# A change to a kernel

A Trainium2 kernel in raw Bass. Each change is traced through the code before it is run; then its result is given, and at the end why.

## The inputs

From the reference program:

~~~python
kernel_name = 'mk_gnn_resnorm_d2_gnn_r8_9c9253'
~~~

The reference program's inputs, by name, type and shape:

~~~text
x: float32 [2500, 256]
src: int32 [82500]
dst: int32 [82500]
edge_attr_3: float32 [82500, 3]
edge_attr_64: float32 [82500, 64]
edge_attr_8: float32 [82500, 8]
edge_weight: float32 [82500]
L0_gnn_fc_w1: float32 [8, 64]
L0_gnn_fc_w2: float32 [64, 320]
L0_gnn_lin_w0: float32 [64, 64]
L0_gnn_lin_w1: float32 [64, 64]
L1_gnn_Wq: float32 [256, 256]
L1_gnn_bq: float32 [256]
L1_gnn_Wk: float32 [256, 256]
L1_gnn_bk: float32 [256]
L1_gnn_Wv: float32 [256, 256]
L1_gnn_bv: float32 [256]
L1_gnn_We: float32 [64, 32]
L1_gnn_be: float32 [32]
L1_gnn_Wo: float32 [256, 256]
L1_gnn_bo: float32 [256]
L1_gnn_ln1_g: float32 [256]
L1_gnn_ln1_b: float32 [256]
L1_gnn_ln2_g: float32 [256]
L1_gnn_ln2_b: float32 [256]
L1_gnn_W1: float32 [256, 1024]
L1_gnn_b1: float32 [1024]
L1_gnn_W2: float32 [1024, 256]
L1_gnn_b2: float32 [256]
L1_gnn_alpha: float32 [1]
L1_gnn_beta: float32 [1]
~~~

## The kernel

This version passes the check below. Parts that the changes do not touch are left out, as marked.

~~~python
from contextlib import ExitStack
import numpy as np
import concourse.bass as bass
from concourse import mybir
F32 = mybir.dt.float32
BF16 = mybir.dt.bfloat16
I32 = mybir.dt.int32
ALU = mybir.AluOpType
ACT = mybir.ActivationFunctionType
AX = mybir.AxisListType
P = 128
NODES = 2500
EDGES = 82500
MUL = 64
D = 4 * MUL
HEADS = 8
DH = D // HEADS
ED = 64
NB = 8
NH = 64
NPATH = 5
# ... lines 22 to 24 left out
WINDOWS = -(-NODES // P)
CHUNKS = 4
SUPER = CHUNKS * P
BLOCKS = P // HEADS
COLS = -(-(-(-EDGES // P)) // BLOCKS) * BLOCKS
GROUPS = COLS // BLOCKS
BLOCK_EDGES = GROUPS * P
SUPERS = COLS // CHUNKS
EDGES_PAD = COLS * P
NODES_PAD = WINDOWS * P
SPAN = 32
IDLE = WINDOWS
TURN = 4
TABLE = -(-(SUPERS * WINDOWS + 2 * TURN) // 512) * 512
MAX_TURNS = TABLE // TURN - 2
FAR = 4096.0
NEG = -1.0e30
# ... lines 42 to 44 left out
def step_of(nc, eng, code_row, i):
    code = eng.value_load(code_row[0:1, bass.ds(i, 1)], min_val=0, max_val=(SUPERS - 1) * SPAN + IDLE)
    sc = nc.s_assert_within(eng.snap(code // SPAN), 0, SUPERS - 1,
                            skip_runtime_bounds_check_because="a step's code holds a super-chunk's number")
    w = nc.s_assert_within(eng.snap(code % SPAN), 0, IDLE,
                           skip_runtime_bounds_check_because="a step's code holds a window's number")
    return sc, w
def one_hots(dve, g, out, sc, w):
    nodes = g.iota_node[:, bass.ds(w * P, P)].rearrange("p (a n) -> p a n", a=1).broadcast_to([P, CHUNKS, P])
    receivers = g.rec[:, bass.ds(sc * CHUNKS, CHUNKS), 0:1].broadcast_to([P, CHUNKS, P])
    return dve.tensor_tensor(out, nodes, receivers, ALU.is_equal)
def stage_tables(nc, g):
    with ExitStack() as ctx:
        def sb(name, shape, dt=F32):
            return ctx.enter_context(nc.sbuf_tensor(name, shape, dt))
# ... lines 60 to 75 left out
        after = sb("after", [P, 2])
# ... lines 77 to 91 left out
        ps_t = ctx.enter_context(nc.psum_tensor("ps_t", [P, 2, 512], F32))
        ps_n = ctx.enter_context(nc.psum_tensor("ps_n", [P, 512], F32))
        ps_c = ctx.enter_context(nc.psum_tensor("ps_c", [1, 2, 512], F32))
# ... lines 95 to 106 left out
        t_pe = ctx.enter_context(nc.semaphore("t_pe"))
# ... lines 108 to 160 left out
        def _(pe):
# ... lines 162 to 178 left out
            with pe.Fori(0, blocks) as b:
# ... lines 180 to 184 left out
                mm.then_inc(t_made, 1)
        @block.vector
        def _(dve):
            done = [0]
            def then(ins):
                done[0] += 1
                ins.then_inc(t_dve, 1)
# ... lines 192 to 207 left out
            dve.tensor_reduce(length[:], vec2[:], AX.X, ALU.add).then_inc(t_len, 1)
# ... lines 209 to 239 left out
            then(dve.tensor_scalar(g.turns[:], total_i[:], TURN.bit_length() - 1, None, ALU.arith_shift_right))
            then(dve.tensor_scalar(step_blocks[:], total_i[:], 9, None, ALU.arith_shift_right))
            then(dve.tensor_copy(blocks_f[:], step_blocks[:]))
            then(dve.tensor_scalar(blocks_f[:], blocks_f[:], 1.0, float(TABLE // 512), ALU.add, ALU.min))
# ... lines 244 to 247 left out
            dve.tensor_scalar(g.starts[:, 3:], ps_n[0:1, P:P + SUPERS - 3], float(TURN), None, ALU.add)
            blocks = dve.value_load(step_blocks[0:1, 0:1], min_val=1, max_val=TABLE // 512)
            with dve.Fori(0, blocks) as b:
                steps = iota_step[:, bass.ds(b * 512, 512)]
                for c in range(2):
                    dve.tensor_scalar(from_first[:, c, :], steps, first[:, c:c + 1], None, ALU.is_ge).then_inc(t_from, 1)
                    dve.wait_ge(t_from, b * 2 + c + 1)
                    ins = dve.scalar_tensor_tensor(member[:, c, :], steps, after[:, c:c + 1], from_first[:, c, :],
                                                   ALU.is_lt, ALU.mult)
                ins.then_inc(t_mem, 1)
                dve.wait_ge(t_made, b + 1)
                dve.tensor_tensor(code_t[:], ps_c[:, 1, :], iota_step[0:1, bass.ds(b * 512, 512)],
                                  ALU.mult).then_inc(t_code, 1)
                dve.wait_ge(t_code, b * 3 + 1)
                dve.scalar_tensor_tensor(code_t[:], ps_c[:, 0, :], float(IDLE), code_t[:], ALU.add,
                                         ALU.add).then_inc(t_code, 1)
                dve.wait_ge(t_code, b * 3 + 2)
                dve.tensor_copy(g.code[:, bass.ds(b * 512, 512)], code_t[:]).then_inc(t_code, 1)
                dve.wait_ge(t_code, b * 3 + 3)
            dve.wait_ge(t_act, 1)
            then(dve.tensor_scalar(length[:], length[:], 1e-9, None, ALU.add))
            then(dve.reciprocal(inv_len[:], length[:]))
            for j in range(3):
                dve.scalar_tensor_tensor(g.rec[:, :, 1 + j], vec[:, :, j], float(np.sqrt(3.0)), inv_len[:],
                                         ALU.mult, ALU.mult)
            dve.wait_ge(t_w, 16 * 2 * (1 + NPATH))
            dve.tensor_scalar(g.w1[:], g.w1[:], 1.0 / float(np.sqrt(NB)), None, ALU.mult)
            out = 1.0 / (np.sqrt(NH) * AVG_NEIGH * np.sqrt(MUL))
            r2, r3 = 1.0 / np.sqrt(2.0), 1.0 / np.sqrt(3.0)
            for path, scale in enumerate((r2, r3 * r2, r3, r3 * r2, r3)):
                cols = g.w2[:, :, path * MUL:(path + 1) * MUL]
                dve.tensor_scalar(cols, cols, float(out * scale), None, ALU.mult)
def stage_messages(nc, g):
    with ExitStack() as ctx:
        def sb(name, shape, dt=F32):
            return ctx.enter_context(nc.sbuf_tensor(name, shape, dt))
        emb = sb("emb", [P, 2, SUPER // 2])
        hid = sb("hid", [2 * NH, 2, SUPER // 2])
        idx = sb("idx", [P, TURN, CHUNKS], I32)
        feat = sb("feat", [P, TURN, CHUNKS, 2, 4, MUL])
# ... lines 288 to 301 stand in the diff
        m_idx = ctx.enter_context(nc.semaphore("m_idx"))
        m_ask = ctx.enter_context(nc.semaphore("m_ask"))
        m_reca = ctx.enter_context(nc.semaphore("m_reca"))
        m_vsh = ctx.enter_context(nc.semaphore("m_vsh"))
# ... lines 306 to 324 stand in the diff
            load(1, 1)
            with sp.Fori(0, turns) as t:
                for u in range(TURN):
                    load(t * TURN + u + 2, u + 2)
        @block.gpsimd
        def _(pool):
# ... lines 331 to 337 stand in the diff
                for c in range(CHUNKS):
                    pool.indirect_dma_start(
# ... lines 340 to 361 stand in the diff
            def prepare(i, u, landed):
# ... lines 363 to 373 stand in the diff
                                             scale=rec_a[:, u % 2, c, 1 + j:2 + j])
                ins.then_inc(m_vsh, 1)
            prepare(0, 0, 16 * CHUNKS)
            with act.Fori(0, turns) as t:
                for u in range(1, TURN + 1):
                    prepare(t * TURN + u, u, (t + 1 + u // TURN) * (16 * CHUNKS))
# ... lines 380 to 481 stand in the diff
            return ctx.enter_context(nc.sbuf_tensor(name, shape, dt))
        w_qkv = sb("w_qkv", [P, 2, 3 * D])
        b_row = sb("b_row", [P, 3 * D])
        gain = sb("gain", [P, 2])
        shift = sb("shift", [P, 2])
# ... lines 487 to 502 left out
        ps_a = ctx.enter_context(nc.psum_tensor("ps_a2", [P, 512], F32))
        ps_u = ctx.enter_context(nc.psum_tensor("ps_u", [P, 512], F32))
        ps_n = ctx.enter_context(nc.psum_tensor("ps_n2", [P, 512], F32))
        ps_q = ctx.enter_context(nc.psum_tensor("ps_q", [P, 512], F32))
        ps_kv = ctx.enter_context(nc.psum_tensor("ps_kv", [P, 512], F32))
# ... lines 508 to 529 left out
        def _(sp):
# ... lines 531 to 539 left out
            with sp.Fori(0, WINDOWS // 2) as t:
                for u in range(2):
# ... lines 542 to 545 left out
                    rows = bass.ds(w * P, P)
                    sp.dma_start(g.k_rows[rows, :], kv[:, u, 0:D]).then_inc(p_st[u], 16)
                    sp.dma_start(g.v_rows[rows, :], kv[:, u, D:2 * D]).then_inc(p_st[u], 16)
# ... lines 549 to 552 left out
        def _(act):
            act.sem_inc(p_kv, 1)
            act.sem_inc(p_turn, 1)
            for u in range(2):
                act.sem_inc(p_st[u], 32)
# ... lines 558 to 561 left out
            def sums_out(w):
                act.wait_ge(p_turn, w + 2)
                act.activation(agg_t[:].rearrange("p a b -> p (a b)"), ps_a[:, 0:D], ACT.Copy).then_inc(p_aggt, 1)
# ... lines 565 to 573 left out
            with act.Fori(0, WINDOWS // 2) as t:
                for u in range(2):
# ... lines 576 to 578 left out
                    for k in range(2):
                        ins = act.activation(xn_t[:, k, :], ps_n[:, k * P:(k + 1) * P], ACT.Identity,
                                             bias=shift[:, k:k + 1], scale=gain[:, k:k + 1])
                    ins.then_inc(p_xnt, 1)
# ... lines 583 to 669 left out
def stage_scores(nc, g):
    with ExitStack() as ctx:
        def sb(name, shape, dt=F32):
            return ctx.enter_context(nc.sbuf_tensor(name, shape, dt))
# ... lines 674 to 677 left out
        hot = sb("hot3", [P, 2, CHUNKS, P], BF16)
# ... lines 679 to 683 left out
        part = sb("part", [P, 2, CHUNKS, HEADS])
        ps_t = ctx.enter_context(nc.psum_tensor("ps_t3", [P, 2, 2, SUPER], BF16))
        ps_e = ctx.enter_context(nc.psum_tensor("ps_e", [P, 2, 512], F32))
        ps_x = ctx.enter_context(nc.psum_tensor("ps_x", [P, 2, CHUNKS, D], F32))
# ... lines 688 to 710 left out
        def _(sp):
# ... lines 712 to 715 left out
            with sp.Fori(0, turns) as t:
                for u in range(TURN):
# ... lines 718 to 720 left out
                    sp.dma_start(ef[0:ED, u % 2, :], g.ef_t[:, bass.ds(sc * SUPER, SUPER)]).then_inc(ef_landed[u % 2], 16)
        @block.gpsimd
        def _(pool):
            pool.memset(g.score[:], 0.0).then_inc(c_zero, 1)
            pool.sem_inc(c_sum, TURN)
            def gather(s, u):
                pool.tensor_copy(idx[:, u, :], g.src_i[:, bass.ds(s * CHUNKS, CHUNKS)]).then_inc(c_idx, 1)
                pool.wait_ge(c_idx, s + 1)
                pool.sem_inc(c_ask, 1)
# ... lines 730 to 734 left out
            def landed(u, count):
                pool.wait_ge(key_landed[u], count)
                pool.sem_inc(c_land, 1)
# ... lines 738 to 741 left out
            with pool.Fori(1, SUPERS // TURN) as t:
                for u in range(TURN):
# ... lines 744 to 746 left out
                    pool.sem_inc(c_ask, 1)
# ... lines 748 to 751 left out
        def _(act):
            turns = act.value_load(g.turns[0:1, 0:1], min_val=0, max_val=MAX_TURNS)
            act.sem_inc(c_mul, 2)
            def make_hots(i, u):
                sc, w = step_of(nc, act, g.code, i)
# ... lines 757 to 759 left out
                for c in range(CHUNKS):
                    ins = act.activation(away[:, c, :], g.iota_node[:, bass.ds(w * P, P)], ACT.Abs,
                                         bias=rec_a[:, u % 2, c:c + 1], scale=-1.0)
                ins.then_inc(c_away, 1)
                act.wait_ge(c_away, i + 1)
                act.activation(hot[:, u % 2], away[:], ACT.Relu, bias=g.ones[:, 0:1], scale=-1.0).then_inc(c_hot, 1)
# ... lines 766 to 774 left out
        def _(pe):
            pe.wait_ge(c_w, 32)
            pe.wait_ge(c_id, 2)
            turns = pe.value_load(g.turns[0:1, 0:1], min_val=0, max_val=MAX_TURNS)
            with pe.Fori(0, turns) as t:
                for u in range(TURN):
                    i = t * TURN + u
                    _sc, w = step_of(nc, pe, g.code, i)
                    pe.wait_ge(c_hot, i + 1)
                    for c in range(CHUNKS):
                        mm = pe.transpose(ps_t[:, u % 2, 0, c * P:(c + 1) * P], hot[:, u % 2, c, :], ident_b[:])
                    mm.then_inc(c_turn, 1)
                    pe.wait_ge(ef_landed[u % 2], t * (16 * TURN // 2) + 16 * (u // 2 + 1))
                    pe.wait_ge(c_mul, i + 1)
                    for c in range(CHUNKS):
                        mm = pe.matmul(ps_e[:, u % 2, c * DH:(c + 1) * DH], ef[:, u % 2, c * P:(c + 1) * P], w_e[:],
                                       start=True, stop=True, skip_group_check=True)
                    mm.then_inc(c_eps, 1)
                    pe.wait_ge(c_hott, i + 1)
                    for c in range(CHUNKS):
                        for n in range(3):
                            mm = pe.matmul(ps_x[:, u % 2, c, :], hot_t[:, u % 2, c * P:(c + 1) * P],
                                           g.q3[:, bass.ds(w, 1), n, :].rearrange("p a d -> p (a d)"),
                                           start=(n == 0), stop=(n == 2), skip_group_check=True)
                    mm.then_inc(c_qx, 1)
        @block.vector
        def _(dve):
            dve.sem_inc(c_add, 1)
            dve.sem_inc(c_red, 1)
            dve.memset(ef[ED:ED + 1], 1.0).then_inc(c_id, 1)
            dve.tensor_copy(ident_b[:], g.ident[:]).then_inc(c_id, 1)
            dve.memset(part[:], 0.0).then_inc(c_add, 1)
            dve.wait_ge(c_zero, 1)
            turns = dve.value_load(g.turns[0:1, 0:1], min_val=0, max_val=MAX_TURNS)
            def add_part(i, u, sc):
                mine = g.score[:, bass.ds(sc * CHUNKS, CHUNKS), :]
                dve.wait_ge(c_add, i + 2)
                dve.wait_ge(c_red, i + 1)
                dve.tensor_tensor(mine, mine, part[:, (u + 1) % 2], ALU.add).then_inc(c_add, 1)
            with dve.Fori(0, turns) as t:
                for u in range(TURN):
                    i = t * TURN + u
                    if u == 0:
                        sc, _w = step_of(nc, dve, g.code, i)
                    dve.wait_ge(c_land, sc + 1)
                    dve.wait_ge(c_eps, i + 3)
                    slot = nc.s_assert_within(dve.snap(sc % TURN), 0, TURN - 1,
                                              skip_runtime_bounds_check_because="a remainder of TURN")
                    rows = key[:, bass.ds(slot, 1)].rearrange("p a c h d -> p (a c) h d")
                    k = k_edge[:, u % 2]
                    edge_part = ps_e[:, u % 2, 0:CHUNKS * DH].rearrange("p (c h d) -> p c h d", c=CHUNKS, h=1)
# ... lines 826 to 832 stand in the diff
                    dve.wait_ge(c_sum, i + 1 + TURN)
                    dve.wait_ge(c_qx, i + 1)
                    flat = k.rearrange("p c h d -> p (c h d)")
                    dve.tensor_tensor(flat, flat, ps_x[:, u % 2].rearrange("p c d -> p (c d)"),
# ... lines 837 to 843 stand in the diff
        def sb(name, shape, dt=F32):
            return ctx.enter_context(nc.sbuf_tensor(name, shape, dt))
        best = sb("best", [P, WINDOWS + 1, HEADS])
        hot = sb("hot4", [P, CHUNKS, P])
        hot_t = sb("hot_t4", [P, CHUNKS, P])
# ... lines 849 to 853 left out
        ps_m = ctx.enter_context(nc.psum_tensor("ps_m", [P, HEADS, P], F32))
        ps_h = ctx.enter_context(nc.psum_tensor("ps_h4", [P, CHUNKS, P], F32))
        ps_b = ctx.enter_context(nc.psum_tensor("ps_b", [P, CHUNKS, HEADS], F32))
# ... lines 857 to 868 left out
        def _(sp):
            sp.dma_start(g.dst_r[:], bass.AP(g.dst_row.tensor, 0, [[BLOCK_EDGES, BLOCKS], [0, HEADS],
# ... lines 871 to 873 left out
        def _(pe):
            steps = pe.value_load(g.apart_steps[0:1, 0:1], min_val=1, max_val=TABLE)
            with pe.Fori(0, steps) as i:
                pe.wait_ge(a_most, i + 1)
                for h in range(HEADS):
                    mm = pe.transpose(ps_m[:, h, :], most[:, h, :], g.ident[:])
                mm.then_inc(a_turn, 1)
            with pe.Fori(0, steps) as i:
                _sc, w = step_of(nc, pe, g.code, i)
                pe.wait_ge(a_hot, i + 1)
                for c in range(CHUNKS):
                    mm = pe.transpose(ps_h[:, c, :], hot[:, c, :], g.ident[:])
                mm.then_inc(a_hott, 1)
                pe.wait_ge(a_out, i + 1)
                for c in range(CHUNKS):
                    mm = pe.matmul(ps_b[:, c, :], hot_t[:, c, :],
                                   best[:, bass.ds(w, 1), :].rearrange("p a h -> p (a h)"), start=True, stop=True,
                                   skip_group_check=True)
                mm.then_inc(a_max, 1)
        @block.vector
        def _(dve):
            LINKS = 5 + 3 * CHUNKS - 2
            dve.memset(best[:], NEG)
            dve.tensor_tensor(g.score[:], g.score[:],
                              g.ew[:].rearrange("p (c h) -> p c h", h=1).broadcast_to([P, COLS, HEADS]),
                              ALU.mult).then_inc(a_start, 1)
            dve.wait_ge(a_start, 1)
            steps = dve.value_load(g.apart_steps[0:1, 0:1], min_val=1, max_val=TABLE)
            with dve.Fori(0, steps) as i:
                link = [i * LINKS]
                def then(ins):
                    link[0] = link[0] + 1
                    ins.then_inc(a_link, 1)
                    dve.wait_ge(a_link, link[0])
                sc, w = step_of(nc, dve, g.code, i)
# ... lines 909 to 911 left out
                for c in range(CHUNKS):
                    out = most if c == 0 else mine
                    at = hot[:, c:c + 1, :].broadcast_to([P, HEADS, P])
                    score = s[:, c, :].rearrange("p (h a) -> p h a", a=1).broadcast_to([P, HEADS, P])
                    then(dve.tensor_tensor(out[:], at, score, ALU.mult))
                    ins = dve.tensor_tensor(out[:], out[:], outside[:, c:c + 1, :].broadcast_to([P, HEADS, P]),
# ... lines 918 to 924 left out
                rows = best[:, bass.ds(w, 1), :].rearrange("p a h -> p (a h)")
                then(dve.tensor_tensor(rows, rows, step_best[:], ALU.max))
            with dve.Fori(0, steps) as i:
                sc, w = step_of(nc, dve, g.code, i)
                one_hots(dve, g, hot[:], sc, w).then_inc(a_hot, 1)
# ... lines 930 to 933 left out
                dve.scalar_tensor_tensor(there, ps_b[:], g.unsorted[:], there, ALU.mult, ALU.add).then_inc(a_link2, 1)
                dve.wait_ge(a_link2, i + 1)
def stage_softmax(nc, g):
    with ExitStack() as ctx:
        def sb(name, shape, dt=F32):
            return ctx.enter_context(nc.sbuf_tensor(name, shape, dt))
        row = sb("row", [P, BLOCK_EDGES])
# ... lines 941 to 949 left out
        ps_r = ctx.enter_context(nc.psum_tensor("ps_r", [P, 4, 512], F32))
        ps_e = ctx.enter_context(nc.psum_tensor("ps_e4", [P, 512], F32))
        x_ew = ctx.enter_context(nc.semaphore("x_ew"))
        x_turn = ctx.enter_context(nc.semaphore("x_turn"))
# ... lines 954 to 960 left out
        GB = 4
# ... lines 962 to 1001 left out
        def _(dve):
# ... lines 1003 to 1043 left out
            for n in range(NG):
                part = slice(n * GB * P, min((n + 1) * GB, GROUPS) * P)
                dve.scalar_tensor_tensor(row[:, part], top[:, part], g.sorted[:], row[:, part], ALU.mult,
                                         ALU.add).then_inc(x_dve, 1)
# ... lines 1048 to 1053 left out
def stage_values(nc, g):
    with ExitStack() as ctx:
        def sb(name, shape, dt=F32):
            return ctx.enter_context(nc.sbuf_tensor(name, shape, dt))
        idx = sb("idx5", [P, TURN, CHUNKS], I32)
        val = sb("val", [P, TURN, CHUNKS, HEADS, DH])
        hot = sb("hot5", [P, 2, CHUNKS, P])
        msg = sb("msg5", [P, 2, CHUNKS, D + HEADS])
        ps_a = ctx.enter_context(nc.psum_tensor("ps_a5", [P, 2, 512], F32))
# ... lines 1063 to 1074 left out
        def _(sp):
# ... lines 1076 to 1082 left out
            for tile, b, n in ((g.b_o, g.bo, D), (g.b_2, g.b2, D), (g.alpha_s, g.alpha, 1), (g.beta_s, g.beta, 1)):
                sp.dma_start(tile[:], b.rearrange("(a d) -> a d", a=1).broadcast_to([P, n])).then_inc(v_ahead, 16)
# ... lines 1085 to 1093 left out
        def _(pool):
            pool.sem_inc(v_msg, TURN)
            def gather(u, count):
                pool.wait_ge(v_idx[u], count)
                pool.sem_inc(v_ask, 1)
# ... lines 1099 to 1103 left out
            def landed(u, count):
                pool.wait_ge(val_landed[u], count)
                pool.sem_inc(v_land, 1)
            for u in range(TURN):
                gather(u, 16)
                if u > 0:
                    landed(u - 1, 16 * CHUNKS)
            with pool.Fori(1, SUPERS // TURN) as t:
                for u in range(TURN):
                    steps = pool.value_load(g.starts[0:1, bass.ds(t * TURN + u, 1)], min_val=TURN,
                                            max_val=TABLE + TURN)
                    pool.wait_ge(v_msg, steps)
                    pool.sem_inc(v_ask, 1)
                    gather(u, (t + 1) * 16)
                    landed((u - 1) % TURN, t * (16 * CHUNKS) if u == 0 else (t + 1) * (16 * CHUNKS))
            landed(TURN - 1, 16 * CHUNKS * (SUPERS // TURN))
        @block.tensor
        def _(pe):
            turns = pe.value_load(g.turns[0:1, 0:1], min_val=0, max_val=MAX_TURNS)
            pe.wait_ge(v_clear, 1)
            with pe.Fori(0, turns) as t:
                for u in range(TURN):
# ... lines 1126 to 1128 left out
                    for c in range(CHUNKS):
                        mm = pe.matmul(ps_a[:, u % 2, 0:D + HEADS], hot[:, u % 2, c, :], msg[:, u % 2, c, :],
                                       start=(c == 0), stop=(c == CHUNKS - 1))
                    mm.then_inc(v_sum, 1)
        @block.vector
        def _(dve):
            dve.sem_inc(v_sum, 2)
            dve.sem_inc(v_acc, 1)
            dve.memset(ps_a[:], 0.0).then_inc(v_clear, 1)
            dve.wait_ge(v_clear, 1)
            turns = dve.value_load(g.turns[0:1, 0:1], min_val=0, max_val=MAX_TURNS)
            def add_sums(i, u, w):
                dve.wait_ge(v_sum, i + 2)
                dve.wait_ge(v_acc, i + 1)
                dve.tensor_tensor(g.acc[:, bass.ds(w, 1), :], g.acc[:, bass.ds(w, 1), :],
                                  ps_a[:, (u + 1) % 2:(u + 1) % 2 + 1, 0:D + HEADS], ALU.add).then_inc(v_acc, 1)
            with dve.Fori(0, turns) as t:
                for u in range(TURN):
# ... lines 1147 to 1153 stand in the diff
                    one_hots(dve, g, hot[:, u % 2], sc, w)
                    dve.wait_ge(v_p, i + 1)
                    dve.wait_ge(v_land, sc + 1)
                    slot = nc.s_assert_within(dve.snap(sc % TURN), 0, TURN - 1,
                                              skip_runtime_bounds_check_because="a remainder of TURN")
                    rows = val[:, bass.ds(slot, 1)].rearrange("p a c h d -> p (a c) h d")
                    p = m[:, :, D:].rearrange("p c (h d) -> p c h d", d=1).broadcast_to([P, CHUNKS, HEADS, DH])
                    dve.tensor_tensor(m[:, :, 0:D].rearrange("p c (h d) -> p c h d", h=HEADS), rows, p,
# ... lines 1162 to 1168 stand in the diff
    HALF = FT // 2
    with ExitStack() as ctx:
        def sb(name, shape, dt=F32):
            return ctx.enter_context(nc.sbuf_tensor(name, shape, dt))
        den = sb("den", [P, HEADS])
        att = sb("att", [P, D])
# ... lines 1175 to 1188 left out
        ps_a = ctx.enter_context(nc.psum_tensor("ps_a6", [P, 512], F32))
        ps_o = ctx.enter_context(nc.psum_tensor("ps_o", [P, 512], F32))
        ps_n = ctx.enter_context(nc.psum_tensor("ps_n6", [P, 512], F32))
        ps_f = ctx.enter_context(nc.psum_tensor("ps_f", [P, FT, P], F32))
        ps_y = ctx.enter_context(nc.psum_tensor("ps_y", [P, 512], F32))
# ... lines 1194 to 1223 left out
        def _(act):
            def attention_out(w):
                act.wait_ge(o_turn, w + 1)
                act.activation(att_t[:].rearrange("p a b -> p (a b)"), ps_a[:, 0:D], ACT.Copy).then_inc(o_attt, 1)
            def normed_out(w):
                act.wait_ge(o_turn2, w + 1)
                for k in range(2):
                    ins = act.activation(xn_t[:, k, :], ps_n[:, k * P:(k + 1) * P], ACT.Identity,
                                         bias=g.ln2_shift[:, k:k + 1], scale=g.ln2_gain[:, k:k + 1])
                ins.then_inc(o_xnt, 1)
            def gelu(w, half):
                act.wait_ge(o_ff, w * 2 + half + 1)
                for f in range(half * HALF, (half + 1) * HALF):
                    ins = act.activation(gel[:, f, :], ps_f[:, f, :], ACT.Gelu, bias=g.b1_s[:, f:f + 1])
                ins.then_inc(o_gel, 1)
# ... lines 1239 to 1253 left out
        def _(pe):
            def turn_attention(w):
                pe.wait_ge(o_att, w + 1)
                for k in range(2):
                    mm = pe.transpose(ps_a[:, k * P:(k + 1) * P], att[:, k * P:(k + 1) * P], g.ident[:])
                mm.then_inc(o_turn, 1)
            def project(w):
                pe.wait_ge(o_attt, w + 1)
                for k in range(2):
                    mm = pe.matmul(ps_o[:, 0:D], att_t[:, k, :], g.w_o[:, k, :], start=(k == 0), stop=(k == 1))
                mm.then_inc(o_o, 1)
            def turn_normed(w):
                pe.wait_ge(o_xn, w + 1)
                for k in range(2):
                    mm = pe.transpose(ps_n[:, k * P:(k + 1) * P], xn[:, k * P:(k + 1) * P], g.ident[:])
                mm.then_inc(o_turn2, 1)
            def hidden(half):
                for f in range(half * HALF, (half + 1) * HALF):
                    for k in range(2):
                        mm = pe.matmul(ps_f[:, f, :], g.w_1[:, k, f * P:(f + 1) * P], xn_t[:, k, :],
                                       start=(k == 0), stop=(k == 1), skip_group_check=True)
                mm.then_inc(o_ff, 1)
            def output(fs):
                for f in fs:
                    mm = pe.matmul(ps_y[:, 0:D], gel[:, f, :], g.w_2[:, f, :], start=(f == 0), stop=(f == FT - 1),
                                   skip_group_check=True)
# ... lines 1280 to 1297 left out
        def _(dve):
            dve.sem_inc(o_read, 1)
            for u in range(2):
                dve.sem_inc(o_st[u], 16)
# ... lines 1302 to 1310 left out
            def divide(w):
# ... lines 1312 to 1316 left out
                dve.tensor_tensor(att[:].rearrange("p (h d) -> p h d", h=HEADS),
                                  now[:, 0:D].rearrange("p (h d) -> p h d", h=HEADS),
                                  den[:].rearrange("p (h d) -> p h d", d=1).broadcast_to([P, HEADS, DH]),
                                  ALU.mult).then_inc(o_att, 1)
            def attention(w, u):
                link = [w * FIRST]
                def then(ins):
                    link[0] = link[0] + 1
                    ins.then_inc(o_first, 1)
# ... lines 1326 to 1328 left out
                then(dve.tensor_tensor(t_o[:], ps_o[:, 0:D], g.b_o[:], ALU.add))
                then(dve.scalar_tensor_tensor(x2[:, u, :], t_o[:], g.alpha_s[:], x1, ALU.mult, ALU.add))
                norm(0, w, x2[:, u, :], xn[:], then).then_inc(o_xn, 1)
                dve.tensor_tensor(x2[:, u, :], x2[:, u, :], x1, ALU.add)
# ... lines 1333 to 1335 left out
            with dve.Fori(0, WINDOWS // 2) as t:
                for u in range(2):
                    w = t * 2 + u
                    link = [w * LAST]
                    def then(ins):
                        link[0] = link[0] + 1
                        ins.then_inc(o_last, 1)
# ... lines 1343 to 1346 left out
                    dve.tensor_tensor(y[:], ps_y[:, 0:D], g.b_2[:], ALU.add).then_inc(o_read, 1)
                    dve.wait_ge(o_read, w + 2)
                    then(dve.scalar_tensor_tensor(y[:], y[:], g.beta_s[:], x2[:, u, :], ALU.mult, ALU.add))
                    dve.wait_ge(o_st[u], t * 16 + 16)
                    ins = norm(1, w, y[:], res[:, u, :], then)
                    ins.then_inc(o_res, 1)
def build(nc, g):
    g.k_rows = nc.dram_tensor("k_rows", (NODES_PAD, D), F32).ap()
    g.v_rows = nc.dram_tensor("v_rows", (NODES_PAD, D), F32).ap()
    with ExitStack() as ctx:
        def sb(name, shape, dt=F32, within=ctx):
            return within.enter_context(nc.sbuf_tensor(name, shape, dt))
# ... lines 1359 to 1367 stand in the diff
        g.sorted = sb("sorted", [P, 1])
        g.unsorted = sb("unsorted", [P, 1])
        g.src_i = sb("src_i", [P, COLS], I32)
        g.ew = sb("ew", [P, COLS])
        g.rec = sb("rec", [P, COLS, 4])
        g.acc = sb("acc", [P, WINDOWS + 2, D + HEADS])
        g.w1 = sb("w1", [P, 2 * NH])
        g.w2 = sb("w2", [2 * NH, 2, NPATH * MUL])
# ... lines 1376 to 1384 left out
        with ExitStack() as runs:
            g.dst_r = sb("dst_r", [P, BLOCK_EDGES + 2], I32, within=runs)
# ... lines 1387 to 1410 left out
def by_half(a):
    rows = by_feature(a)
    return np.ascontiguousarray(rows.reshape(len(rows), SUPERS, 2, SUPER // 2).transpose(2, 0, 1, 3)
                                .reshape(2 * len(rows), EDGES_PAD // 2))
# ... lines 1415 to 1485 left out
~~~

## The check

Each version is built for the chip and then run in the instruction-level simulator with its race detector on. The run must end, and the outputs must be finite and agree with the reference within bounds. A version can fail by a data race, a semaphore race, a deadlock, NaN or inf, wrong values, a read of memory that it has not written, or a refusal by the build. The simulator fills memory that was never written with NaN and refuses most reads of bytes that still belong to an earlier tile.

## Change 1, to the kernel above

~~~diff
--- before.py
+++ after.py
@@ -288,14 +288,13 @@
         rec_a = sb("rec_a", [P, 2, CHUNKS, 4])
         vsh = sb("vsh", [P, TURN, CHUNKS, 3, 4, MUL])
         hot = sb("hot", [P, 2, CHUNKS, P])
-        msg = sb("msg", [P, CHUNKS, 3, 4, MUL])
+        msg = sb("msg", [P, 2, CHUNKS, 3, 4, MUL])
         ps_h = ctx.enter_context(nc.psum_tensor("ps_h", [2 * NH, 2, 512], F32))
         ps_w = ctx.enter_context(nc.psum_tensor("ps_w", [P, CHUNKS, 512], F32))
         ps_a = ctx.enter_context(nc.psum_tensor("ps_a", [P, 2, 512], F32))
         m_zero = ctx.enter_context(nc.semaphore("m_zero"))
         m_emb = [ctx.enter_context(nc.semaphore(f"m_emb{u}")) for u in range(2)]
         m_snd = [ctx.enter_context(nc.semaphore(f"m_snd{u}")) for u in range(TURN)]
-        m_emb_used = ctx.enter_context(nc.semaphore("m_emb_used"))
         m_hps = ctx.enter_context(nc.semaphore("m_hps"))
         m_hid = ctx.enter_context(nc.semaphore("m_hid"))
         m_w = ctx.enter_context(nc.semaphore("m_w"))
@@ -306,19 +305,18 @@
         m_cross = ctx.enter_context(nc.semaphore("m_cross"))
         m_dot = ctx.enter_context(nc.semaphore("m_dot"))
         m_prod = ctx.enter_context(nc.semaphore("m_prod"))
-        m_msg = ctx.enter_context(nc.semaphore("m_msg"))
         m_used = ctx.enter_context(nc.semaphore("m_used"))
         m_clear = ctx.enter_context(nc.semaphore("m_clear"))
         m_acc = ctx.enter_context(nc.semaphore("m_acc"))
         block = ctx.enter_context(nc.Block())
         @block.sync
         def _(sp):
-            sp.sem_inc(m_emb_used, 2)
+            sp.sem_inc(m_hps, 2)
             turns = sp.value_load(g.turns[0:1, 0:1], min_val=0, max_val=MAX_TURNS)
             sp.wait_ge(m_zero, 1)
             def load(i, u):
                 sc, _w = step_of(nc, sp, g.code, i)
-                sp.wait_ge(m_emb_used, i + 1)
+                sp.wait_ge(m_hps, i + 1)
                 sp.dma_start(emb[0:2 * NB, u % 2, :],
                              g.emb_t[:, bass.ds(sc * (SUPER // 2), SUPER // 2)]).then_inc(m_emb[u % 2], 16)
             load(0, 0)
@@ -331,7 +329,7 @@
             turns = pool.value_load(g.turns[0:1, 0:1], min_val=0, max_val=MAX_TURNS)
             def gather(i, u):
                 sc, _w = step_of(nc, pool, g.code, i)
-                pool.wait_ge(m_prod, i * 2 + 2)
+                pool.wait_ge(m_prod, i + 1)
                 pool.tensor_copy(idx[:, u, :], g.src_i[:, bass.ds(sc * CHUNKS, CHUNKS)]).then_inc(m_idx, 1)
                 pool.wait_ge(m_idx, i + 1)
                 pool.sem_inc(m_ask, 1)
@@ -340,22 +338,11 @@
                         out=feat[:, u, c, 0, :, :].rearrange("p a b -> p (a b)"), out_offset=None, in_=g.x_rows,
                         in_offset=bass.IndirectOffsetOnAxis(ap=idx[:, u, c:c + 1], axis=0),
                     ).then_inc(m_snd[u], 16)
-            def cross(i, u):
-                pool.wait_ge(m_vsh, i + 1)
-                pool.sem_inc(m_ask, 1)
-                v = vsh[:, u % TURN]
-                for k in range(3):
-                    a, b = (k + 1) % 3, (k + 2) % 3
-                    ins = pool.tensor_tensor(feat[:, u % TURN, :, 1, 1 + k, :], v[:, :, b, 1 + a, :], v[:, :, a, 1 + b, :],
-                                             ALU.subtract)
-                ins.then_inc(m_cross, 1)
             for u in range(TURN - 1):
                 gather(u, u)
-            cross(0, 0)
             with pool.Fori(0, turns) as t:
                 for u in range(TURN):
                     gather(t * TURN + u + TURN - 1, (u + TURN - 1) % TURN)
-                    cross(t * TURN + u + 1, u + 1)
         @block.scalar
         def _(act):
             turns = act.value_load(g.turns[0:1, 0:1], min_val=0, max_val=MAX_TURNS)
@@ -363,11 +350,11 @@
                 sc, _w = step_of(nc, act, g.code, i)
                 act.activation(rec_a[:, u % 2, :, :], g.rec[:, bass.ds(sc * CHUNKS, CHUNKS), :],
                                ACT.Copy).then_inc(m_reca, 1)
-                act.wait_ge(m_hps, i + 1)
+                act.wait_ge(m_hps, i + 3)
                 act.activation(hid[:, u % 2, :], ps_h[:, u % 2, 0:SUPER // 2], ACT.Silu).then_inc(m_hid, 1)
                 act.wait_ge(m_reca, i + 1)
                 act.wait_ge(m_snd[u % TURN], landed)
-                act.wait_ge(m_prod, i * 2 + 2)
+                act.wait_ge(m_prod, i + 1)
                 for c in range(CHUNKS):
                     for j in range(3):
                         ins = act.activation(vsh[:, u % TURN, c, j, :, :], feat[:, u % TURN, c, 0, :, :], ACT.Copy,
@@ -380,102 +367,94 @@
         @block.tensor
         def _(pe):
             turns = pe.value_load(g.turns[0:1, 0:1], min_val=0, max_val=MAX_TURNS)
-            def hidden(i, u, landed):
+            def hidden(u, landed):
                 pe.wait_ge(m_emb[u % 2], landed)
                 pe.matmul(ps_h[:, u % 2, 0:SUPER // 2], g.w1[:], emb[:, u % 2, :], start=True, stop=True,
                           skip_group_check=True).then_inc(m_hps, 1)
-                pe.wait_ge(m_hps, i + 1)
-                pe.sem_inc(m_emb_used, 1)
-            def weights(i, u, c):
-                half, at = c // 2, (c % 2) * P
-                pe.matmul(ps_w[:, c, 0:NPATH * MUL], hid[:, u % 2, at:at + P], g.w2[:, half, :], start=True,
-                          stop=True).then_inc(m_w, 1)
-            hidden(0, 0, 16)
-            hidden(1, 1, 16)
-            pe.wait_ge(m_hid, 1)
-            for c in range(CHUNKS):
-                weights(0, 0, c)
+            def weights(i, u):
+                pe.wait_ge(m_hid, i + 1)
+                for c in (0, 2, 1, 3):
+                    half, at = c // 2, (c % 2) * P
+                    rows = slice(half * NH, (half + 1) * NH)
+                    mm = pe.matmul(ps_w[:, c, 0:NPATH * MUL], hid[rows, u % 2, at:at + P], g.w2[rows, half, :],
+                                   start=True, stop=True, skip_group_check=True)
+                    mm.then_inc(m_w, 1)
+            hidden(0, 16)
+            hidden(1, 16)
+            weights(0, 0)
             pe.wait_ge(m_clear, 1)
             with pe.Fori(0, turns) as t:
                 for u in range(TURN):
                     i = t * TURN + u
-                    hidden(i + 2, u, t * (16 * TURN // 2) + 16 * (u // 2 + 2))
-                    pe.wait_ge(m_acc, i + 1)
+                    hidden(u, t * (16 * TURN // 2) + 16 * (u // 2 + 2))
+                    pe.wait_ge(m_prod, i + 1 + TURN)
+                    weights(i + 1, u + 1)
+                    out = ps_a[:, u % 2, :]
                     for c in range(CHUNKS):
-                        if c % 2 == 0:
-                            pe.wait_ge(m_msg, i * 2 + c // 2 + 1)
-                        out = ps_a[:, u % 2, :]
-                        rows = msg[:, c].rearrange("p a b c -> p a (b c)")
+                        rows = msg[:, u % 2, c].rearrange("p a b c -> p a (b c)")
                         pe.matmul(out[:, 0:D], hot[:, u % 2, c, :], rows[:, 0, :], start=(c == 0), stop=False,
                                   skip_group_check=True)
-                        pe.matmul(out[:, MUL:D], hot[:, u % 2, c, :], rows[:, 2, MUL:D], start=False,
-                                  stop=(c == CHUNKS - 1), skip_group_check=True).then_inc(m_used, 1)
-                        if c == 0:
-                            pe.wait_ge(m_hid, i + 2)
-                        weights(i + 1, u + 1, c)
+                        pe.matmul(out[:, 0:D], hot[:, u % 2, c, :], rows[:, 1, :], start=False, stop=False,
+                                  skip_group_check=True)
+                        mm = pe.matmul(out[:, MUL:D], hot[:, u % 2, c, :], rows[:, 2, MUL:D], start=False,
+                                       stop=(c == CHUNKS - 1), skip_group_check=True)
+                    mm.then_inc(m_used, 1)
         @block.vector
         def _(dve):
-            dve.sem_inc(m_prod, 2 * TURN)
-            dve.sem_inc(m_used, CHUNKS)
+            dve.sem_inc(m_prod, TURN)
+            dve.sem_inc(m_used, 2)
             dve.sem_inc(m_acc, 1)
             dve.memset(emb[:], 0.0).then_inc(m_zero, 1)
             dve.memset(ps_a[:], 0.0).then_inc(m_clear, 1)
             dve.wait_ge(m_clear, 1)
             turns = dve.value_load(g.turns[0:1, 0:1], min_val=0, max_val=MAX_TURNS)
             def add_sums(i, u, w):
-                dve.wait_ge(m_used, i * CHUNKS + CHUNKS)
                 dve.wait_ge(m_acc, i + 1)
                 dve.tensor_tensor(g.acc[:, bass.ds(w, 1), 0:D], g.acc[:, bass.ds(w, 1), 0:D],
-                                  ps_a[:, (u + 1) % 2:(u + 1) % 2 + 1, 0:D], ALU.add).then_inc(m_acc, 1)
-            def sum_paths(i, pair):
-                m = msg[:, pair * 2:pair * 2 + 2]
-                dve.wait_ge(m_prod, i * 2 + pair + 1 + 2 * TURN)
-                dve.tensor_tensor(m[:, :, 0], m[:, :, 0], m[:, :, 1], ALU.add).then_inc(m_msg, 1)
-            sc, w = step_of(nc, dve, g.code, 0)
-            one_hots(dve, g, hot[:, 0], sc, w)
+                                  ps_a[:, u % 2:u % 2 + 1, 0:D], ALU.add).then_inc(m_acc, 1)
             with dve.Fori(0, turns) as t:
                 for u in range(TURN):
                     i = t * TURN + u
-                    dve.wait_ge(m_vsh, i + 1)
-                    v, f = vsh[:, u], feat[:, u]
-                    dot = f[:, :, 1, 0, :]
-                    dve.tensor_tensor(dot, v[:, :, 0, 1, :], v[:, :, 1, 2, :], ALU.add).then_inc(m_dot, 1)
-                    if u == 0:
+                    sc, w = step_of(nc, dve, g.code, i)
+                    if u < 2:
                         _sc, w_before = step_of(nc, dve, g.code_before, i)
                     else:
-                        w_before = w_now
+                        w_before = earlier.pop(0)
+                    if u == 0:
+                        earlier = []
+                    earlier.append(w)
+                    v, f = vsh[:, u], feat[:, u]
+                    at = lambda row, part: v.offset + row * D + part * MUL
+                    cut = lambda offset, step: bass.AP(v.tensor, offset, [v.ap[0], [3 * D, CHUNKS], [step, 2], [1, MUL]])
+                    dot = f[:, :, 1, 0, :]
+                    dve.wait_ge(m_used, i + 1)
+                    one_hots(dve, g, hot[:, u % 2], sc, w)
+                    add_sums(i, u, w_before)
+                    dve.wait_ge(m_vsh, i + 1)
+                    dve.tensor_tensor(dot, v[:, :, 0, 1, :], v[:, :, 1, 2, :], ALU.add).then_inc(m_dot, 1)
+                    dve.tensor_tensor(f[:, :, 1, 1, :], v[:, :, 2, 2, :], v[:, :, 1, 3, :], ALU.subtract)
+                    dve.tensor_tensor(f[:, :, 1, 2:4, :], cut(at(0, 3), D - 2 * MUL), cut(at(2, 1), MUL - 2 * D),
+                                      ALU.subtract).then_inc(m_cross, 1)
                     dve.wait_ge(m_dot, i * 2 + 1)
                     dve.tensor_tensor(dot, dot, v[:, :, 2, 3, :], ALU.add).then_inc(m_dot, 1)
-                    for pair in range(2):
-                        two = slice(pair * 2, pair * 2 + 2)
-                        dve.wait_ge(m_used, i * CHUNKS + pair * 2 + 2)
-                        dve.wait_ge(m_w, i * CHUNKS + pair * 2 + 2)
-                        wt = ps_w[:, two, 0:NPATH * MUL].rearrange("p c (a b) -> p c a b", a=NPATH)
-                        dve.tensor_tensor(msg[:, two, 2, 1:4, :], wt[:, :, 4:5, :].broadcast_to([P, 2, 3, MUL]),
-                                          v[:, two, :, 0, :], ALU.mult)
-                        if pair == 0:
-                            dve.wait_ge(m_dot, i * 2 + 2)
-                        dve.tensor_tensor(msg[:, two, 0:2, 0, :], wt[:, :, 0:2, :], f[:, two, :, 0, :], ALU.mult)
-                        if pair == 0:
-                            dve.wait_ge(m_cross, i + 1)
-                        for c in range(2):
-                            by = wt[:, c, 2:4, :].rearrange("p (a o) b -> p a o b", o=1)
-                            ins = dve.tensor_tensor(msg[:, pair * 2 + c, 0:2, 1:4, :],
-                                                    by.broadcast_to([P, 2, 3, MUL]), f[:, pair * 2 + c, :, 1:4, :],
-                                                    ALU.mult)
-                        ins.then_inc(m_prod, 1)
-                        if pair == 0:
-                            add_sums(i, u, w_before)
-                            if u == 0:
-                                _sc, w_now = step_of(nc, dve, g.code, i)
-                            else:
-                                w_now = w
-                        else:
-                            sc, w = step_of(nc, dve, g.code, i + 1)
-                        sum_paths(i, pair)
-                    one_hots(dve, g, hot[:, (u + 1) % 2], sc, w)
-            _sc, w_before = step_of(nc, dve, g.code_before, turns * TURN)
-            add_sums(turns * TURN, TURN, w_before)
+                    m = msg[:, u % 2]
+                    wt = ps_w[:, :, 0:NPATH * MUL].rearrange("p c (a b) -> p c a b", a=NPATH)
+                    dve.wait_ge(m_w, i * CHUNKS + CHUNKS)
+                    dve.tensor_tensor(m[:, :, 2, 1:4, :], wt[:, :, 4:5, :].broadcast_to([P, CHUNKS, 3, MUL]),
+                                      v[:, :, :, 0, :], ALU.mult)
+                    dve.tensor_tensor(m[:, :, 0, 1:4, :], wt[:, :, 2:3, :].broadcast_to([P, CHUNKS, 3, MUL]),
+                                      f[:, :, 0, 1:4, :], ALU.mult)
+                    dve.wait_ge(m_cross, i + 1)
+                    dve.tensor_tensor(m[:, :, 1, 1:4, :], wt[:, :, 3:4, :].broadcast_to([P, CHUNKS, 3, MUL]),
+                                      f[:, :, 1, 1:4, :], ALU.mult)
+                    dve.wait_ge(m_dot, i * 2 + 2)
+                    dve.tensor_tensor(m[:, :, 0:2, 0, :], wt[:, :, 0:2, :], f[:, :, :, 0, :],
+                                      ALU.mult).then_inc(m_prod, 1)
+            for k in range(2):
+                i = turns * TURN + k
+                _sc, w_before = step_of(nc, dve, g.code_before, i)
+                dve.wait_ge(m_used, i + 1)
+                add_sums(i, k, w_before)
 def stage_project(nc, g):
     with ExitStack() as ctx:
         def sb(name, shape, dt=F32):
@@ -826,7 +805,7 @@
                     dve.tensor_tensor(k, rows, edge_part.broadcast_to([P, CHUNKS, HEADS, DH]),
                                       ALU.add).then_inc(c_sum, 1)
                     if u == 0:
-                        sc_before, _w = step_of(nc, dve, g.code_before, i)
+                        sc_before, _w = step_of(nc, dve, g.code_last, i)
                     next_sc, _w = step_of(nc, dve, g.code, i + 1)
                     add_part(i, u, sc_before)
                     sc_before, sc = sc, next_sc
@@ -837,7 +816,7 @@
                                       ALU.mult).then_inc(c_mul, 1)
                     dve.wait_ge(c_mul, i + 3)
                     dve.tensor_reduce(part[:, u % 2], k, AX.X, ALU.add).then_inc(c_red, 1)
-            sc_before, _w = step_of(nc, dve, g.code_before, turns * TURN)
+            sc_before, _w = step_of(nc, dve, g.code_last, turns * TURN)
             add_part(turns * TURN, TURN, sc_before)
 def stage_apart(nc, g):
     with ExitStack() as ctx:
@@ -1147,7 +1126,7 @@
                     i = t * TURN + u
                     sc, w = step_of(nc, dve, g.code, i)
                     if u == 0:
-                        _sc, w_before = step_of(nc, dve, g.code_before, i)
+                        _sc, w_before = step_of(nc, dve, g.code_last, i)
                     m = msg[:, u % 2]
                     dve.wait_ge(v_sum, i + 1)
                     dve.tensor_copy(m[:, :, D:], g.score[:, bass.ds(sc * CHUNKS, CHUNKS), :]).then_inc(v_p, 1)
@@ -1162,7 +1141,7 @@
                                       ALU.mult).then_inc(v_msg, 1)
                     add_sums(i, u, w_before)
                     w_before = w
-            _sc, w_before = step_of(nc, dve, g.code_before, turns * TURN)
+            _sc, w_before = step_of(nc, dve, g.code_last, turns * TURN)
             add_sums(turns * TURN, TURN, w_before)
 def stage_output(nc, g):
     FT = FF // P
@@ -1359,9 +1338,9 @@
         g.ident = sb("ident", [P, P])
         g.ones = sb("ones", [P, P])
         g.iota_node = sb("iota_node", [P, (WINDOWS + 1) * P])
-        codes = sb("codes", [1, TABLE + 1], I32)
+        codes = sb("codes", [1, TABLE + 2], I32)
         g.codes = codes
-        g.code, g.code_before = codes[:, 1:TABLE + 1], codes[:, 0:TABLE]
+        g.code, g.code_last, g.code_before = codes[:, 2:TABLE + 2], codes[:, 1:TABLE + 1], codes[:, 0:TABLE]
         g.turns = sb("turns", [1, 1], I32)
         g.starts = sb("starts", [1, SUPERS], I32)
         g.apart_steps = sb("apart_steps", [1, 1], I32)
~~~

### Trace

1. Hunks in order.
- Messages buffers: `msg` gains a leading 2. `m_emb_used` and `m_msg` are removed.
- Sync: `m_hps` starts at 2, and `load` waits on it.
- Pool: `gather` waits `m_prod >= i + 1`, and `cross` is gone.
- Scalar: waits become `m_hps >= i + 3` and `m_prod >= i + 1`.
- Tensor: K=64 weight matmuls, three message matmuls per chunk, one `m_used` per step.
- Vector: the cross product moves here, products cover four chunks, and `add_sums` lags two steps.
- Scores and values: `code_before` becomes `code_last`.
- Build: `codes` has TABLE + 2 columns and three views.

2. Does `emb` get overwritten too early? Slots are i % 2. `load(2)` waits `m_hps >= 3`, which is the initial 2 plus hidden(0). `load(i)` needs i+1, which is i-1 hidden matmuls, the last being hidden(i-2), the slot's previous reader. The increment sits on the matmul itself, so it signals completion.

3. Could the initial 2 on `m_hps` and PE's increments stand in for one another? PE's first increment needs `m_emb[0] >= 16`, from a DMA that sync issues after its `sem_inc`. The 2 therefore precedes every PE increment. Act's wait for step 0 at 3 means hidden(0), and its wait for step 1 at 4 means hidden(1). The wait is unambiguous.

4. `ps_h` and `hid`. hidden(i+2) rewrites bank i % 2. In the previous iteration weights(i) waited `m_hid >= i + 1`, so silu(i) had read it; for i=0 the call `weights(0, 0)` before the loop does that. Silu(i+2) rewrites `hid[:, i % 2]` after hidden(i+2) completed, and that matmul follows weights(i) in PE order. The Trainium skill says matmuls start and complete in program order. Both reuses are ordered.

5. K=64 matmuls: `hid[rows, ...]` and `g.w2[rows, half, :]` share start partition 0 or 64, a legal row position. Different row tiles of one tiling mode must not write one bank and quadrant at once. Order 0, 2, 1, 3 writes banks 0, 2, 1, 3 of `ps_w` [P, 4, 512] F32, one 2 KiB bank each, so no pair shares one. Are values kept? Before, all 128 rows contracted against `w2[:, half]` with hidden units of both halves, which is only right if the other half's rows are zero; dropping them changes nothing. `t_w` at 16 * 2 * (1 + NPATH) matches one load per half and path, and one more per half. The loading lines are left out.

6. `ps_w` handshake: `mm.then_inc(m_w, 1)` is inside the chunk loop, four per step. DVE waits i*4+4: 4 for step 0, 8 for step 1. PE writes weights(i+1) only after `m_prod >= i + 5`. `m_prod` begins at 4 and gains one on each step's last product, so i+5 means step i's reads are done. No bank of `ps_w` is read and written together.

7. `ps_a`, by hand. DVE step 0: `m_used` 2 >= 1; it adds the zeroed bank 0. Step 1: 2 >= 2, zero bank 1. Step 2: needs 3, so PE step 0 is complete, and bank 0 is added. PE step 2 rewrites bank 0 after `m_prod >= 7`, i.e. DVE step 2 complete, whose `add_sums` came earlier in the strict FIFO. Tail, T = 4*turns: k=0 waits T+1, so PE step T-2 is done, bank 0; k=1 waits T+2, so step T-1, bank 1. T is even, so parity fits. Bank reads and writes stay apart.

8. The window paired with each sum. `code_before[i]` is codes[i], which is code[i-2]. Within a turn: u=0 and u=1 load it. After them `earlier` is [w0, w1]; u=2 pops w0, u=3 pops w1. The tail reads code[T-2] and code[T-1]. Correct in every position. `code_last[i]` is codes[i+1] = code[i-1], as the old name gave scores and values.

9. Who writes codes[0] and codes[1]? The tables loop writes `g.code[...]`, now from column 2. Messages reads codes[0] and codes[1] at i=0 and 1, and the later stages read codes[1]. The write of the leading cells is in left-out, unchanged lines. A whole-tile fill of `g.codes` would cover both; a write of column 0 alone would not. The printed code does not decide it. The existing extra name `g.codes` is at least consistent with a whole fill.

10. `hot` and `msg`, slot i % 2: DVE writes both after `m_used >= i + 1`, so PE step i-2 has finished. PE reads after `m_prod >= i + 5`, which follows all of step i's writes in FIFO order.

11. Values. Old pool cross: k=0 is v[2,2]-v[1,3], k=1 is v[0,3]-v[2,1], k=2 is v[1,1]-v[0,2]. New k=0 matches. First cut: 3M, then 3M+4M-2M = 5M, i.e. row 1 part 1. Second cut: 8M+M = 9M, then 9M+M-8M = 2M, i.e. row 0 part 2. Both match, inside the 12M of a chunk; chunk step 3*D is right. The negative step is along the free dimension, a form the Trainium skill's SBUF page reports measured on VectorE. Shapes are [P, 4, 2, 64] throughout.

12. Products: part 2 uses wt 4 with v part 0; parts 0 and 1, components 1:4, use wt 2 and 3; component 0 uses wt 0 and 1. Same as before. PE adds rows 0, 1 and 2 directly, replacing `sum_paths`. `msg[..., 2, 0, :]` is unwritten, but PE reads only `MUL:D` there. The first matmul with start=True covers 0:D, so later ones accumulate. Each product has one PSUM input.

13. Same-engine hazards: the second dot add waits `m_dot` 2i+1, component 0 waits 2i+2; the cross readers wait `m_cross >= i + 1`, whose increment is on the later of two FIFO writes. `g.acc` chains through `m_acc`, 1 at start.

14. Gathers: gather(i+3) waits `m_prod >= i + 4`, so DVE step i-1, last user of that `feat` slot, is done; its `idx` was consumed because step i-1 needed `m_snd`. Act's `vsh` slot for step i waits i+1, so step i-4 is done. Part 1 of `feat` now has only DVE as writer.

15. Cycles? DVE step i needs PE step i-2, weights(i) from PE iteration i-1, and act's prepare(i). PE iteration i needs DVE step i and prepare(i+1)'s silu, which needs hidden(i+1), already issued, and `m_prod` and gathers no further than step i+1's own wait. Act is at prepare(i+1) needing `m_prod >= i + 2`, DVE step i-3. No cycle. `m_ask` has no printed waiter.

16. Space: `msg` adds 12288 bytes. The stage's printed tiles make 114880 bytes, persistent ones about 69 KB, `g.score` about 21 KB; several persistent tiles are left out, so the total cannot be formed. It leaves some doubt.

17. Weighing. No printed line yields a fault. The riskiest new access is codes[1] at the first steps, resting on an unseen fill; next is the space. The riskiest ordering, reuse of `ps_a`, is closed by `pe.wait_ge(m_prod, i + 1 + TURN)`. A pass is expected.

Verdict before the run: it passes the check (chance of passing: 80 in 100).

### Result

The version passed the check.

## Why change 1 passed

A near version failed with a data race:

~~~text
RaceCondition: Single-core race (core 0)
READ(acc) without proper synchronization with prior op WRITE(acc) which is DVE instruction #1866, but this READ is only synchronized with DVE instructions through #1865.
Prior Instruction I-1436 : DVE TensorTensor out=[dt.float32@acc_set:R[DVE_tmp_1443][[5808, 128], [1, 256]]] in=[dt.float32@acc_set:R[DVE_tmp_1443][[5808, 128], [1, 256]], dt.float32@ps_a_set:[[1024, 128], [1, 256]]] op=AluOpType.add  update:S[m_acc]++1
[cut]
~~~

From that version to this one:

~~~diff
--- before.py
+++ after.py
@@ -404,4 +404,5 @@
             dve.sem_inc(m_prod, TURN)
             dve.sem_inc(m_used, 2)
+            dve.sem_inc(m_acc, 1)
             dve.memset(emb[:], 0.0).then_inc(m_zero, 1)
             dve.memset(ps_a[:], 0.0).then_inc(m_clear, 1)
@@ -409,4 +410,5 @@
             turns = dve.value_load(g.turns[0:1, 0:1], min_val=0, max_val=MAX_TURNS)
             def add_sums(i, u, w):
+                dve.wait_ge(m_acc, i + 1)
                 dve.tensor_tensor(g.acc[:, bass.ds(w, 1), 0:D], g.acc[:, bass.ds(w, 1), 0:D],
                                   ps_a[:, u % 2:u % 2 + 1, 0:D], ALU.add).then_inc(m_acc, 1)
~~~

The easiest place to break is `g.acc`. `add_sums` reads and rewrites a window's 256 columns in place, and two successive steps can belong to one window. Each add therefore needs its predecessor's write to be complete.

`dve.sem_inc(m_acc, 1)` starts the count at 1, and each add gives one increment. `dve.wait_ge(m_acc, i + 1)` then passes only when all i earlier adds have completed. The two tail adds take the same wait.

The near version lacks exactly these two lines. Its message names an earlier DVE add into `acc`, with `ps_a` as input, as the unsynchronized write. That add updates `m_acc`, but nothing waits on it. The reader is cut; it is likely a later `add_sums`, since the only differing lines order those adds.

The rule is in the message (a READ of `acc` must be synchronized with the earlier DVE WRITE) and in the Trainium skill's VectorE page: the DRAIN does not make a same-engine read-after-write safe.

`ps_a` holds separately. The add waits on `m_used`, and PE rewrites the bank only after `pe.wait_ge(m_prod, i + 1 + TURN)`.

On a chip. No chip run of this version is shown, and a pass in the simulator leaves that open.

The trace in hindsight. The forecast was right. Step 13 decided it for the near fault, with "`g.acc` chains through `m_acc`, 1 at start"; steps 2, 4, 6, 7, 10 and 14 closed the buffer reuses.

Step 11 is false in "Shapes are [P, 4, 2, 64] throughout": the k=0 subtract is [P, 4, 64]; only the `cut` pair has the quoted shape.

Step 9 rested on left-out lines for codes[0] and codes[1], step 16 on left-out persistent tiles, and step 5 on unseen loading of `w2`. The pass settles all three for the build and the simulator.

To carry over. When a change delays an in-place accumulation by a step, check that a wait or an explicit drain still orders each VectorE read of the sum after the previous add, because same-engine order alone does not cover a read after a write.
